# A change to a kernel

A Trainium2 kernel in raw Bass. Each change is traced through the code before it is run; then its result is given, and at the end why.

## The inputs

From the reference program:

~~~python
kernel_name = 'mk_prb_d1_jaxref_r4_01b6f6'
~~~

The reference program's inputs, by name, type and shape:

~~~text
L0_attn_X: float32 [8, 1024, 256]
L0_attn_W_Q: float32 [8, 256, 32]
L0_attn_W_K: float32 [8, 256, 32]
L0_attn_W_V: float32 [8, 256, 32]
L0_attn_W_G: float32 [256, 256]
L0_attn_W_O: float32 [256, 256]
L0_attn_gn_weight: float32 [256]
L0_attn_gn_bias: float32 [256]
L0_ffn_w_gate: float32 [704, 256]
L0_ffn_w_up: float32 [704, 256]
L0_ffn_w_down: float32 [256, 704]
~~~

## The kernel

This version passes the check below. Parts that the changes do not touch are left out, as marked.

~~~python
import math
from contextlib import ExitStack
import numpy as np
import concourse.bass as bass
from concourse import mybir
F32 = mybir.dt.float32
F16 = mybir.dt.float16
BF16 = mybir.dt.bfloat16
F32R = mybir.dt.float32r
ALU = mybir.AluOpType
ACT = mybir.ActivationFunctionType
AX_X = mybir.AxisListType.X
P = 128
B, S, D = 8, 1024, 256
H, HD = 8, 32
G = 2
HG = H // G
F = 704
GW = 256
CHUNKS = S // P
TILES = B * CHUNKS
KD = D // P
KF = -(-F // P)
FL = F - (KF - 1) * P
NW = 2 * F // P
BLOCK = 16
SLOTS = 8
RING = 8
EPS = 1e-5
SCALE_BASE = 128
GROW = 2.0**22 * 16 / 15
LEAST = 2.0**22 * (1 + 2.0**-7)
DOWN = 1 - 2.0**-23
SIX = 6.0 - 2.0**-20
ORDER = [*range(HG), *(HG + (r - 1) % HG for r in range(HG))]
def tables():
# ... lines 37 to 49 left out
    causal = np.tile((np.arange(P)[None, :] >= np.arange(P)[:, None])[:, None, :], (1, G, 1))
    by_head = np.eye(P) - np.kron(np.eye(HG), np.full((HD, HD), 1.0 / HD))
    return dict(cos=by_chunk(cos), sin=by_chunk(sin), causal=causal.reshape(P, G * P), ident=np.eye(P), by_head=by_head)
def block_kernel(nc, x, xT, w_qkvg_d, w_o, gn_d, w_gu_d, w_down_d, cos_d, sin_d, causal_d, ident_d, by_head_d, out):
    x_t = x.rearrange("b s d -> (b s) d")
    out_t = out.rearrange("b s d -> (b s) d")
    with ExitStack() as ctx:
        def sb(name, shape, dt=F32):
            return ctx.enter_context(nc.sbuf_tensor(name, shape, dt))
        def sem(name):
            return ctx.enter_context(nc.semaphore(name))
        w_qkvg = sb("w_qkvg", [P, 8, D])
        w_out = sb("w_out", [P, KD, D])
        w_out_hi = sb("w_out_hi", [P, KD, D], F32R)
        w_out_lo = sb("w_out_lo", [P, KD, D], F32R)
        w_qkvg_hi = sb("w_qkvg_hi", [P, KD, 4 * D], F32R)
        w_qkvg_lo = sb("w_qkvg_lo", [P, KD, 4 * D], F32R)
        w_gu_hi = sb("w_gu_hi", [P, KD, 2 * F], F32R)
        w_gu_lo = sb("w_gu_lo", [P, KD, 2 * F], F32R)
        w_dn_hi = sb("w_dn_hi", [P, KF, D], F32R)
        w_dn_lo = sb("w_dn_lo", [P, KF, D], F32R)
        w_sum = sb("w_sum", [P, 8])
        w_mean = sb("w_mean", [P, 8])
        gn = sb("gn", [P, 2, D])
# ... lines 74 to 85 left out
        NBW = (NW * D + KD * F) // BLOCK
# ... lines 87 to 90 left out
        x_in = sb("x_in", [P, SLOTS, D])
# ... lines 92 to 126 left out
        zT_hi = sb("zT_hi", [P, KD, P], F32R)
# ... lines 128 to 138 left out
        hq = sb("hq", [P, KF * P])
        hT_hi = sb("hT_hi", [P, KF, P], F32R)
        hT_lo = sb("hT_lo", [P, KF - 1, P], F32R)
        y_out = sb("y_out", [P, 2, D])
        bank0 = ctx.enter_context(nc.psum_tensor("bank0", [P, 512], F32))
        bank1 = ctx.enter_context(nc.psum_tensor("bank1", [P, 512], F32))
        quad = ctx.enter_context(nc.psum_tensor("quad", [P, HG + 1, 512], F32))
        bank7 = ctx.enter_context(nc.psum_tensor("bank7", [P, 512], F32))
        bank = [bank0[:, :], bank1[:, :]] + [quad[:, r, :] for r in range(HG + 1)] + [bank7[:, :]]
# ... lines 148 to 154 left out
        b_y = bank[7][:, 0:D]
        b_zT = bank[7][:, D:2 * D]
        b_hT = [bank[2], bank[3]]
        b_out = bank[6][:, 0:D]
        ident_landed = sem("ident_landed")
        by_head_landed = sem("by_head_landed")
        qkvg_landed = sem("qkvg_landed")
# ... lines 162 to 186 left out
        wo_high = sem("wo_high")
        wo_low = sem("wo_low")
# ... lines 189 to 191 left out
        stored = sem("stored")
        x_peak = sem("x_peak")
        masked0 = sem("masked0")
        h_inverted = sem("h_inverted")
        summed = sem("summed")
        rope_sin = sem("rope_sin")
        xT_low = sem("xT_low")
        rope_cos = sem("rope_cos")
        x_stats = sem("x_stats")
# ... lines 201 to 251 left out
        out_ready = sem("out_ready")
# ... lines 253 to 267 left out
        down_l1 = sem("down_l1")
# ... lines 269 to 271 left out
        def exists(t):
            return 0 <= t < TILES
        def kept(t):
            return t % CHUNKS < CHUNKS - 1
        def kept_upto(t):
            return t // CHUNKS * (CHUNKS - 1) + min(t % CHUNKS + 1, CHUNKS - 1)
        def later(t):
            return t % CHUNKS > 0
        def later_upto(t):
            return t // CHUNKS * (CHUNKS - 1) + t % CHUNKS
        def blocks(ap):
            return ap.rearrange("p (b k) -> p b k", k=BLOCK)
        def heads(ap):
            return ap.rearrange("p (h d) -> p h d", d=HD)
        def quarter(r):
            return slice(r * HD, (r + 1) * HD)
        def place(g, r):
            return quarter((r + g) % HG)
        def pairs(ap):
            return ap.rearrange("p (n t) -> p n t", t=2)
        def pieces(ap):
            return ap.rearrange("p (b c) -> p b c", c=GW)
        def tiles(ap):
            return ap.rearrange("p (k c) -> p k c", c=P)
        def spread(ap, k=BLOCK):
            return ap.unsqueeze(2).broadcast_to([P, ap.shape[1], k])
        def bounds(n):
            return PARTS[n], slice(PARTS[n].start // BLOCK, PARTS[n].stop // BLOCK)
        def weight_group(m):
            n, k = divmod(m, 2)
            if n < GU_PARTS:
                cols = GU_COLS[n]
                return w_gu_hi[:, k, cols], w_gu_lo[:, k, cols], lambda b: b[:, 0:cols.stop - cols.start]
            a, z = ((0, 4), (4, KF))[k]
            cols = slice((n - GU_PARTS) * P, (n - GU_PARTS + 1) * P)
            return w_dn_hi[:, a:z, cols], w_dn_lo[:, a:z, cols], lambda b: tiles(b[:, 0:(z - a) * P])
        block = ctx.enter_context(nc.Block())
        @block.sync
        def _(sp):
            def load(t):
                if t >= SLOTS:
                    sp.wait_ge(summed, t - SLOTS + 1)
                if t >= 2:
                    sp.wait_ge(loaded[t % 2], 16 * (t // 2))
                sp.dma_start(x_in[:, t % SLOTS, :], x_t[t * P:(t + 1) * P, :]).then_inc(loaded[t % 2], 16)
            def load_turned(t):
                if t >= SLOTS:
                    sp.wait_ge(x_low, t - SLOTS + 1)
                if t >= 2:
                    sp.wait_ge(xT_loaded[t % 2], 16 * (t // 2))
                sp.dma_start(xT_in[:, t % SLOTS], xT[t]).then_inc(xT_loaded[t % 2], 16)
            def store(t):
                sp.wait_ge(summed, t + 1)
                if t >= 1:
                    sp.wait_ge(stored, 16 * t)
                sp.dma_start(out_t[t * P:(t + 1) * P, :], y_out[:, t % 2, :]).then_inc(stored, 16)
            def load_gate_up(n):
                first, last = PARTS[n].start // D, PARTS[n].stop // D
                sp.dma_start(raw[:, PARTS[n]].rearrange("p (j d) -> p j d", d=D),
                             w_gu_d[:, first:last, :]).then_inc(w_landed[n], 16)
            load(0)
            load_gate_up(0)
            sp.dma_start(by_head[:], by_head_d).then_inc(by_head_landed, 16)
            load_gate_up(1)
            load(1)
            sp.dma_start(w_qkvg[:], w_qkvg_d).then_inc(qkvg_landed, 16)
            load_turned(0)
            load_gate_up(2)
            sp.dma_start(cos[:, 0, :], cos_d[:, 0, :]).then_inc(tables_landed[0], 16)
            sp.dma_start(sin[:, 0, :], sin_d[:, 0, :]).then_inc(tables_landed[0], 16)
            load_turned(1)
            load(2)
            sp.dma_start(causal[:], causal_d).then_inc(mask_landed, 16)
            for k in range(2):
                sp.dma_start(gn[:, k, :], gn_d[k:k + 1, :].broadcast_to([P, D])).then_inc(gn_landed, 16)
            for r in range(KD):
                sp.dma_start(raw[:, PARTS[GU_PARTS + r]], w_down_d[:, r, :]).then_inc(w_landed[GU_PARTS + r], 16)
            sp.dma_start(w_out[:], w_o).then_inc(wo_landed, 16)
            load(3)
            load_turned(2)
            load(4)
            sp.dma_start(cos[:, 1:, :], cos_d[:, 1:, :]).then_inc(tables_landed[1], 16)
            sp.dma_start(sin[:, 1:, :], sin_d[:, 1:, :]).then_inc(tables_landed[1], 16)
            for t in range(5, AHEAD):
                load(t)
            for t in range(3, AHEAD):
                load_turned(t)
            for t in range(TILES):
                if t + AHEAD < TILES:
                    load_turned(t + AHEAD)
                    load(t + AHEAD)
                store(t)
            sp.wait_ge(stored, 16 * TILES)
        @block.gpsimd
        def _(pool):
            pool.memset(power[:], -0.5).then_inc(cleared, 1)
            pool.memset(moments[:], 1.0).then_inc(cleared, 1)
            pool.wait_ge(cleared, 2)
            def step(i):
                if exists(i - 1):
                    t = i - 1
                    pool.wait_ge(h_peak, t + 1)
# ... lines 374 to 382 left out
                if exists(i):
                    t = i
                    pool.wait_ge(rope_cos, t + 1)
                    if t >= 1:
                        pool.wait_ge(kv_ready, kept_upto(t - 1))
                    pool.tensor_tensor(qk[:], qk_cos[:], qk_sin[:], ALU.add).then_inc(rope_add, 1)
                    if i == 0:
                        size(4)
                        divide(4)
                    if i == 1:
                        out_low_parts()
                if exists(i + 1):
                    t = i + 1
                    pool.wait_ge(x_inverted, t + 1)
                    pool.tensor_tensor(blocks(x_quot[:]), blocks(xn[:, t % 2, :]), spread(x_inv[:]), ALU.mult).then_inc(x_divided, 1)
# ... lines 398 to 400 left out
                if exists(i - 1) or exists(i + 2):
# ... lines 402 to 404 left out
                    if exists(t + 3):
                        pool.wait_ge(x_moments, t + 4)
                    pool.tensor_scalar(var_eps[:], moments[:, 1:], EPS, None, ALU.add).then_inc(var_ready, 1)
                    pool.wait_ge(var_ready, t + 4)
                    pool.tensor_tensor(rstd[:, (t + 3) % RING, 0:1 + H], var_eps[:], power[:], ALU.pow).then_inc(rstd_ready, 1)
# ... lines 410 to 426 left out
                if exists(i - 1):
                    t = i - 1
                    pool.wait_ge(y_scaled, t + 1)
                    pool.tensor_tensor(z[:], y_part[:], gate_gn[:, t % 2, 1, :], ALU.add).then_inc(z_ready, 1)
                if exists(i) and exists(i + 1):
                    t = i
# ... lines 433 to 436 left out
            def drain():
                t = TILES - 1
                pool.wait_ge(h_peak, t + 1)
                pool.tensor_scalar(h_scale[:], h_max[:], 1.0 / 6.0, 1e-12, ALU.mult, ALU.max).then_inc(h_scaled, 1)
                pool.wait_ge(h_inverted, t + 1)
                pool.tensor_tensor(blocks(h_quot[:]), blocks(h[:]), spread(h_inv[:]), ALU.mult).then_inc(h_divided, 1)
                pool.wait_ge(gate_silu, t + 1)
                pool.tensor_tensor(gate_gn[:, t % 2, :, :], gate[:].unsqueeze(1).broadcast_to([P, 2, D]), gn[:], ALU.mult).then_inc(gate_scaled, 1)
                pool.wait_ge(y_var, t + 1)
                pool.tensor_scalar(var_eps[:], moments[:, 1:], EPS, None, ALU.add).then_inc(var_ready, 1)
                pool.wait_ge(var_ready, t + 4)
                pool.tensor_tensor(rstd[:, (t + 3) % RING, 0:1 + H], var_eps[:], power[:], ALU.pow).then_inc(rstd_ready, 1)
                pool.wait_ge(rstd_ready, t + 4)
                pool.tensor_tensor(heads(y_gain[:]), heads(gate_gn[:, t % 2, 0, :]), spread(rstd[:, (t + 3) % RING, 1:1 + H], HD), ALU.mult).then_inc(gain_ready, 1)
                pool.wait_ge(y_scaled, t + 1)
                pool.tensor_tensor(z[:], y_part[:], gate_gn[:, t % 2, 1, :], ALU.add).then_inc(z_ready, 1)
            def mean_qkvg(c):
                half = slice(4 * c, 4 * c + 4)
                pool.wait_ge(qkvg_summed, 4 * (c + 1))
                pool.tensor_scalar(w_mean[:, half], w_sum[:, half], -1.0 / D, None, ALU.mult).then_inc(qkvg_mean, 1)
            def centre_qkvg():
                pool.wait_ge(qkvg_mean, 2)
                for j in range(4, 8):
                    pool.tensor_scalar(w_qkvg[:, j, :], w_qkvg[:, j, :], w_mean[:, j:j + 1], None,
                                       ALU.add).then_inc(qkvg_centred[1], 1)
            def size(n):
                cols, at = bounds(n)
                pool.wait_ge(w_scaled[n], 1)
                pool.tensor_scalar(w_scale[:, at], w_max[:, at], 1.0 / 6.0, 1e-12, ALU.mult, ALU.max).then_inc(w_sized, 1)
            def divide(n):
                cols, at = bounds(n)
                pool.wait_ge(w_scaled[n], 3)
                pool.tensor_tensor(blocks(raw[:, cols]), blocks(raw[:, cols]), spread(w_inv[:, at]), ALU.mult).then_inc(w_divided[n], 1)
            def out_low_parts():
                pool.wait_ge(wo_high, 1)
                pool.tensor_tensor(w_out_lo[:], w_out[:], w_out_hi[:].bitcast(F32), ALU.subtract).then_inc(wo_low, 1)
            for i in range(FIRST, 0):
                step(i)
            size(3)
# ... lines 476 to 480 left out
        def _(dve):
            def largest(n):
                cols, at = bounds(n)
                dve.wait_ge(w_landed[n], 16)
                dve.tensor_reduce(w_max[:, at], blocks(raw[:, cols]), AX_X, ALU.max,
                                  apply_absolute_value=True).then_inc(w_scaled[n], 1)
            def invert(n):
                cols, at = bounds(n)
                dve.wait_ge(w_scaled[n], 1)
                dve.reciprocal(w_rec[:, at], w_max[:, at]).then_inc(w_scaled[n], 1)
                dve.wait_ge(w_scaled[n], 2)
                dve.tensor_scalar(w_inv[:, at], w_rec[:, at], SIX, 1e12, ALU.mult, ALU.min).then_inc(w_scaled[n], 1)
            def divide(n):
                cols, at = bounds(n)
                dve.wait_ge(w_scaled[n], 3)
                dve.tensor_tensor(blocks(raw[:, cols]), blocks(raw[:, cols]), spread(w_inv[:, at]), ALU.mult).then_inc(w_divided[n], 1)
            def round_off(n):
                cols, at = bounds(n)
                dve.wait_ge(w_abs, n + 1)
                dve.scalar_tensor_tensor(raw[:, cols], w_magic[:, cols], LEAST, raw[:, cols],
                                         ALU.max, ALU.subtract).then_inc(w_rounded[n], 1)
                dve.wait_ge(w_rounded[n], 1)
                dve.scalar_tensor_tensor(w_grid[:, cols], w_magic[:, cols], LEAST, raw[:, cols],
                                         ALU.max, ALU.subtract).then_inc(w_rounded[n], 1)
                dve.wait_ge(w_rounded[n], 2)
                dve.wait_ge(w_sized, n + 1)
                dve.tensor_tensor(blocks(raw[:, cols]), blocks(w_grid[:, cols]), spread(w_scale[:, at]),
                                  ALU.mult).then_inc(w_rounded[n], 1)
            def low_difference(*groups):
                for m in groups:
                    hi, lo, shaped = weight_group(m)
                    dve.wait_ge(w_high, m + 1)
                    dve.tensor_tensor(lo, shaped(bank[HIGH_BANK[m]]), hi.bitcast(F32), ALU.subtract).then_inc(w_low[m], 1)
            def step(i):
                if exists(i + 1):
# ... lines 516 to 525 left out
                if exists(i - 3):
                    t = i - 3
                    dve.wait_ge(out_ready, t + 1)
                    if t >= 2:
                        dve.wait_ge(stored, 16 * (t - 1))
                    dve.tensor_tensor(y_out[:, t % 2, :], b_out, x_in[:, t % SLOTS, :], ALU.add).then_inc(summed, 1)
                if exists(i):
                    t = i
                    dve.wait_ge(qk_ready, t + 1)
# ... lines 535 to 538 left out
                    dve.wait_ge(xT_high, t + 1)
                    dve.tensor_tensor(xqT_lo[:], tiles(b_xT[:, 0:D]), xqT_hi[:].bitcast(F32), ALU.subtract).then_inc(xT_low, 1)
                    if t <= 1:
                        dve.wait_ge(tables_landed[t], 32)
# ... lines 543 to 655 left out
                    dve.tensor_tensor(probs[:, 2:4, :], quad[:, 2:4, 0:G * P], mask, ALU.mult).then_inc(masked1, 1)
            def residual(t):
                dve.wait_ge(out_ready, t + 1)
                dve.wait_ge(stored, 16 * (t - 1))
                dve.tensor_tensor(y_out[:, t % 2, :], b_out, x_in[:, t % SLOTS, :], ALU.add).then_inc(summed, 1)
            def h_low_part0(t):
                dve.wait_ge(hT_high0, t + 1)
                dve.tensor_tensor(hT_lo[:, 0:3, :], tiles(b_hT[0][:, 0:3 * P]), hT_hi[:, 0:3, :].bitcast(F32),
                                  ALU.subtract).then_inc(hT_low0, 1)
            def h_low_part1(t):
                dve.wait_ge(hT_high1, t + 1)
                dve.tensor_tensor(hT_hi[FL:P, 5, :], b_hT[1][FL:P, 2 * P:3 * P], hT_hi[FL:P, 5, :].bitcast(F32),
                                  ALU.subtract).then_inc(hT_low2, 1)
                dve.tensor_tensor(hT_lo[:, 3:5, :], tiles(b_hT[1][:, 0:2 * P]), hT_hi[:, 3:5, :].bitcast(F32),
                                  ALU.subtract).then_inc(hT_low1, 1)
            def z_low_part(t):
                dve.wait_ge(z_high, t + 1)
                dve.tensor_tensor(zT_lo[:], tiles(b_zT), zT_hi[:].bitcast(F32), ALU.subtract).then_inc(z_low, 1)
            def drain():
                t = TILES - 1
                dve.tensor_tensor(probs[:, 0:2, :], quad[:, 0:2, 0:G * P], mask, ALU.mult).then_inc(masked0, 1)
                z_low_part(t - 1)
                residual(t - 2)
                dve.wait_ge(h_abs, t + 1)
                dve.scalar_tensor_tensor(h_diff[:], h_magic[:], LEAST, h_quot[:], ALU.max, ALU.subtract).then_inc(h_diffed, 1)
                h_low_part0(t - 1)
                dve.wait_ge(squared, t + 1)
                dve.tensor_reduce(moments[:, 2:], heads(y_sq[:]), AX_X, ALU.add).then_inc(y_var, 1)
                h_low_part1(t - 1)
                dve.wait_ge(h_diffed, t + 1)
                dve.scalar_tensor_tensor(h_grid[:], h_magic[:], LEAST, h_diff[:], ALU.max, ALU.subtract).then_inc(h_gridded, 1)
                dve.wait_ge(h_gridded, t + 1)
                dve.tensor_tensor(blocks(hq[:, 0:F]), blocks(h_grid[:]), spread(h_scale[:]), ALU.mult).then_inc(h_quant, 1)
                dve.wait_ge(gain_ready, t + 1)
                dve.tensor_tensor(y_part[:], b_y[:, 0:D], y_gain[:], ALU.mult).then_inc(y_scaled, 1)
                residual(t - 1)
                h_low_part0(t)
                h_low_part1(t)
                z_low_part(t)
                residual(t)
# ... lines 696 to 700 left out
            drain()
        @block.scalar
        def _(act):
            def step(i):
                if exists(i):
                    t = i
                    if i == 2:
                        low_part(9)
                        clear_low_half()
                    act.wait_ge(x_turned, t + 1)
                    act.activation(xqT_hi[:], tiles(b_xT[:, 0:D]), ACT.Copy).then_inc(xT_high, 1)
                    if i == 0:
                        low_part(2, 3)
                        high_part(4, 5)
                        qkvg_high_part(2)
# ... lines 716 to 718 left out
                if exists(i - 2):
                    t = i - 2
                    act.wait_ge(z_turned, t + 1)
                    act.activation(zT_hi[:], tiles(b_zT), ACT.Copy).then_inc(z_high, 1)
                    act.wait_ge(h0_turned, t + 1)
                    act.activation(hT_hi[:, 0:3, :], tiles(b_hT[0][:, 0:3 * P]), ACT.Copy).then_inc(hT_high0, 1)
                    act.wait_ge(h1_turned, t + 1)
                    act.activation(hT_hi[:, 3:6, :], tiles(b_hT[1][:, 0:3 * P]), ACT.Copy).then_inc(hT_high1, 1)
                if exists(i - 1):
                    t = i - 1
                    act.wait_ge(yT_ready, t + 1)
                    act.activation(tiles(yT[:]), quad[:, 2:4, 0:P], ACT.Copy).then_inc(yT_copy, 1)
                    act.wait_ge(h_divided, t + 1)
                    act.activation(h_magic[:], h_quot[:], ACT.Abs, scale=GROW).then_inc(h_abs, 1)
# ... lines 733 to 795 left out
            def z_high_part(t):
                act.wait_ge(z_turned, t + 1)
                act.activation(zT_hi[:], tiles(b_zT), ACT.Copy).then_inc(z_high, 1)
            def h_high_part0(t):
                act.wait_ge(h0_turned, t + 1)
                act.activation(hT_hi[:, 0:3, :], tiles(b_hT[0][:, 0:3 * P]), ACT.Copy).then_inc(hT_high0, 1)
            def h_high_part1(t):
                act.wait_ge(h1_turned, t + 1)
                act.activation(hT_hi[:, 3:6, :], tiles(b_hT[1][:, 0:3 * P]), ACT.Copy).then_inc(hT_high1, 1)
            def drain():
                t = TILES - 1
                z_high_part(t - 1)
                act.wait_ge(h_divided, t + 1)
                act.activation(h_magic[:], h_quot[:], ACT.Abs, scale=GROW).then_inc(h_abs, 1)
                act.wait_ge(yT_ready, t + 1)
                act.activation(tiles(yT[:]), quad[:, 2:4, 0:P], ACT.Copy).then_inc(yT_copy, 1)
                h_high_part0(t - 1)
                act.wait_ge(y_ready, t + 1)
                act.activation(y_sq[:], b_y[:, 0:D], ACT.Square, scale=HD ** -0.5).then_inc(squared, 1)
                h_high_part1(t - 1)
                act.wait_ge(h_quant, t + 1)
                act.activation(hq[:, F:], hq[:, F - FL:F], ACT.Copy).then_inc(h_twice, 1)
                h_high_part0(t)
                h_high_part1(t)
                z_high_part(t)
            def magnitude(n):
                act.wait_ge(w_divided[n], 1)
                act.activation(w_magic[:, PARTS[n]], raw[:, PARTS[n]], ACT.Abs, scale=GROW).then_inc(w_abs, 1)
            def double(n):
                last = slice(PARTS[n].stop - FL, PARTS[n].stop)
                act.wait_ge(w_rounded[n], 3)
                act.activation(w_last[:, n - GU_PARTS, :].rearrange("p (a k) -> p a k", k=FL),
                               raw[:, last].unsqueeze(1).broadcast_to([P, 2, FL]), ACT.Copy).then_inc(w_doubled, 1)
            def high_part(*groups):
                for m in groups:
                    hi, lo, shaped = weight_group(m)
                    act.wait_ge(w_turned, m + 1)
                    act.activation(hi, shaped(bank[HIGH_BANK[m]]), ACT.Copy).then_inc(w_high, 1)
            def low_part(*groups):
                for m in groups:
                    hi, lo, shaped = weight_group(m)
                    act.wait_ge(w_rest, RESTS.index(m) + 1)
                    act.activation(lo, shaped(bank[LOW_BANK[m]]), ACT.Copy).then_inc(w_low[m], 1)
            def clear_low_half():
                for m in (2 * GU_PARTS + 1, 2 * GU_PARTS + 3):
                    act.wait_ge(w_low[m], 1)
                act.activation(w_dn_lo[FL:P, KF - 1, :], w_dn_hi[FL:P, KF - 1, :].bitcast(F32), ACT.Copy,
                               scale=0.0).then_inc(w_cleared, 1)
            def total_qkvg(c):
                act.wait_ge(qkvg_landed, 16)
                for j in range(4 * c, 4 * c + 4):
                    act.activation(w_qkvg[:, j, :], w_qkvg[:, j, :], ACT.Copy,
                                   accum_out=w_sum[:, j:j + 1]).then_inc(qkvg_summed, 1)
            def centre_qkvg():
                act.wait_ge(qkvg_mean, 1)
                for j in range(4):
                    act.activation(w_qkvg[:, j, :], w_qkvg[:, j, :], ACT.Identity, bias=w_mean[:, j:j + 1],
                                   scale=1.0).then_inc(qkvg_centred[0], 1)
            def qkvg_high_part(*groups):
                for m in groups:
                    c, k = divmod(m, KD)
                    act.wait_ge(qkvg_turned, m + 1)
                    act.activation(w_qkvg_hi[:, k, c * 2 * D:(c + 1) * 2 * D], bank[CENTRE_BANK[m]],
                                   ACT.Copy).then_inc(qkvg_high, 1)
            def qkvg_low_part(*groups):
                for m in groups:
                    c, k = divmod(m, KD)
                    act.wait_ge(qkvg_rest, m + 1)
                    act.activation(w_qkvg_lo[:, k, c * 2 * D:(c + 1) * 2 * D], bank[CENTRE_LOW_BANK[m]],
                                   ACT.Copy).then_inc(qkvg_low, 1)
            def out_high_parts():
                act.wait_ge(wo_landed, 16)
                act.activation(w_out_hi[:], w_out[:], ACT.Copy).then_inc(wo_high, 1)
            def load_functions():
                act.wait_ge(cleared, 2)
                act.activation(scratch[:], power[:], ACT.Silu)
            def negate():
                act.wait_ge(ident_landed, 16)
                act.activation(ident_neg[:], ident[:], ACT.Copy, scale=-1.0).then_inc(negated, 1)
            act.dma_start(ident[:], ident_d).then_inc(ident_landed, 16)
            load_functions()
# ... lines 877 to 884 left out
        def _(pe):
            def product(out, hi, lo, w_hi, w_lo, k, start=False, stop=False):
                pe.matmul(out, hi[:, k], w_hi[:, k], start=start, stop=False)
                pe.matmul(out, hi[:, k], w_lo[:, k], start=False, stop=False)
                return pe.matmul(out, lo[:, k], w_hi[:, k], start=False, stop=stop)
            def step(i):
# ... lines 891 to 960 left out
                if exists(i - 2):
# ... lines 962 to 966 left out
                    pe.wait_ge(hT_high0, t + 1)
                    if t >= 1:
                        pe.wait_ge(summed, t)
                    for k in range(3):
                        pe.matmul(b_out, hT_hi[:, k], w_dn_hi[:, k], start=k == 0, stop=False)
                        ins = pe.matmul(b_out, hT_hi[:, k], w_dn_lo[:, k], start=False, stop=False)
                    ins.then_inc(down_h0, 1)
                if exists(i):
                    t = i
# ... lines 976 to 1037 left out
                if exists(i - 2):
                    t = i - 2
                    pe.wait_ge(hT_high1, t + 1)
                    for k in range(3, 5):
                        pe.matmul(b_out, hT_hi[:, k], w_dn_hi[:, k], start=False, stop=False)
                        ins = pe.matmul(b_out, hT_hi[:, k], w_dn_lo[:, k], start=False, stop=False)
                    ins.then_inc(down_h1, 1)
                    pe.wait_ge(hT_low1, t + 1)
                    for k in range(3, 5):
                        pe.matmul(b_out, hT_lo[:, k], w_dn_hi[:, k], start=False, stop=False)
                    pe.matmul(b_out, hT_hi[:, 5], w_dn_hi[:, 5], start=False, stop=False)
                    pe.matmul(b_out, hT_hi[:, 5], w_dn_lo[:, 5], start=False, stop=False).then_inc(down_l1, 1)
                    pe.wait_ge(hT_low0, t + 1)
                    for k in range(3):
                        ins = pe.matmul(b_out, hT_lo[:, k], w_dn_hi[:, k], start=False, stop=False)
                    ins.then_inc(down_l0, 1)
                    if t == 0:
                        pe.wait_ge(wo_low, 1)
                    for k in range(KD):
                        pe.matmul(b_out, zT_hi[:, k], w_out_hi[:, k], start=False, stop=False)
                        ins = pe.matmul(b_out, zT_hi[:, k], w_out_lo[:, k], start=False, stop=False)
                    ins.then_inc(out_high, 1)
                if exists(i):
                    t = i
# ... lines 1062 to 1072 left out
            def turn_z(t):
                pe.wait_ge(z_ready, t + 1)
                for k in range(KD):
                    ins = pe.transpose(b_zT[:, k * P:(k + 1) * P], z[:, k * P:(k + 1) * P], ident[:])
                ins.then_inc(z_turned, 1)
            def turn_h(t):
                for j in range(3):
                    ins = pe.transpose(b_hT[0][:, j * P:(j + 1) * P], hq[:, j * P:(j + 1) * P], ident[:])
                ins.then_inc(h0_turned, 1)
                for j in range(3):
                    ins = pe.transpose(b_hT[1][:, j * P:(j + 1) * P], hq[:, (3 + j) * P:(4 + j) * P], ident[:])
                ins.then_inc(h1_turned, 1)
            def down_first(t):
                pe.wait_ge(hT_high0, t + 1)
                pe.wait_ge(summed, t)
                for k in range(3):
                    pe.matmul(b_out, hT_hi[:, k], w_dn_hi[:, k], start=k == 0, stop=False)
                    ins = pe.matmul(b_out, hT_hi[:, k], w_dn_lo[:, k], start=False, stop=False)
                ins.then_inc(down_h0, 1)
            def down_rest(t):
                pe.wait_ge(hT_high1, t + 1)
                for k in range(3, 5):
                    pe.matmul(b_out, hT_hi[:, k], w_dn_hi[:, k], start=False, stop=False)
                    ins = pe.matmul(b_out, hT_hi[:, k], w_dn_lo[:, k], start=False, stop=False)
                ins.then_inc(down_h1, 1)
                pe.wait_ge(hT_low1, t + 1)
                for k in range(3, 5):
                    pe.matmul(b_out, hT_lo[:, k], w_dn_hi[:, k], start=False, stop=False)
                pe.matmul(b_out, hT_hi[:, 5], w_dn_hi[:, 5], start=False, stop=False)
                pe.matmul(b_out, hT_hi[:, 5], w_dn_lo[:, 5], start=False, stop=False).then_inc(down_l1, 1)
                pe.wait_ge(hT_low0, t + 1)
                for k in range(3):
                    ins = pe.matmul(b_out, hT_lo[:, k], w_dn_hi[:, k], start=False, stop=False)
                ins.then_inc(down_l0, 1)
            def project_out(t):
                pe.wait_ge(z_high, t + 1)
                for k in range(KD):
                    pe.matmul(b_out, zT_hi[:, k], w_out_hi[:, k], start=False, stop=False)
                    ins = pe.matmul(b_out, zT_hi[:, k], w_out_lo[:, k], start=False, stop=False)
                ins.then_inc(out_high, 1)
                pe.wait_ge(z_low, t + 1)
                for k in range(KD):
                    ins = pe.matmul(b_out, zT_lo[:, k], w_out_hi[:, k], start=False, stop=k == KD - 1)
                ins.then_inc(out_ready, 1)
            def drain():
                t = TILES - 1
                for k in range(KD):
                    ins = pe.matmul(b_out, zT_lo[:, k], w_out_hi[:, k], start=False, stop=k == KD - 1)
                ins.then_inc(out_ready, 1)
                turn_z(t - 1)
                pe.wait_ge(masked1, t + 1)
                for g in range(G):
                    for r in range(HG):
                        rows = place(g, r)
                        ins = pe.matmul(b_yT[g][quarter(r), :], state[rows, g * HD:(g + 1) * HD], qT[rows, g, :], start=True, stop=False)
                ins.then_inc(st_ready, 1)
                pe.wait_ge(masked0, t + 1)
                for g in range(G):
                    for r in range(HG):
                        head = (g * HG + r) * HD
                        ins = pe.matmul(b_yT[g][quarter(r), :], val[:, head:head + HD], probs[:, (r + g) % HG, g * P:(g + 1) * P],
                                        start=False, stop=True)
                ins.then_inc(yT_ready, 1)
                turn_h(t - 1)
                pe.wait_ge(yT_copy, t + 1)
                pe.wait_ge(z_low, t)
                for g in range(G):
                    ins = pe.transpose(b_y[:, g * P:(g + 1) * P], yT[:, g * P:(g + 1) * P], ident[:])
                ins.then_inc(y_ready, 1)
                down_first(t - 1)
                down_rest(t - 1)
                project_out(t - 1)
                pe.wait_ge(h_twice, t + 1)
                turn_h(t)
                down_first(t)
                turn_z(t)
                down_rest(t)
                project_out(t)
            def sources(m):
                n, k = divmod(m, 2)
                first = PARTS[n].start
                if n < GU_PARTS:
                    return [raw[:, t * D + k * P:t * D + (k + 1) * P] for t in range(first // D, PARTS[n].stop // D)]
                if k == 0:
                    return [raw[:, first + j * P:first + (j + 1) * P] for j in range(4)]
                return [raw[:, first + 4 * P:first + 5 * P], w_last[:, n - GU_PARTS, :]]
# ... lines 1159 to 1172 left out
            def turn_rest(*groups):
                for m in groups:
                    hi, lo, shaped = weight_group(m)
                    b = bank[LOW_BANK[m]]
                    pe.wait_ge(w_high, m + 1)
                    if m == 2:
                        pe.wait_ge(qkvg_high, 2)
                    if m == 3:
                        pe.wait_ge(qkvg_low, 1)
                    for j, src in enumerate(sources(m)):
                        pe.matmul(b[:, j * P:(j + 1) * P], src, ident[:], start=j == 0, stop=False, is_transpose=True)
                    pe.matmul(shaped(b), ident_neg[:], hi, start=False, stop=True).then_inc(w_rest, 1)
# ... lines 1185 to 1224 left out
AHEAD = 7
FIRST, LAST = -4, 66
GU_COLS = [slice(0, 2 * (F - 2 * GW)), slice(2 * (F - 2 * GW), 2 * (F - GW)), slice(2 * (F - GW), 2 * F)]
GU_PARTS = len(GU_COLS)
PARTS = ([slice(c.start // P * D, c.stop // P * D) for c in GU_COLS]
         + [slice(NW * D + r * F, NW * D + (r + 1) * F) for r in range(KD)])
HIGH_BANK = [6, 7, 6, 7, 6, 7, 6, 7, 6, 6]
LOW_BANK = [4, 0, 2, 3, 6, 7, 6, 7, 6, 6]
CENTRE_BANK = [1, 2, 5, 5]
CENTRE_LOW_BANK = [3, 5, 5, 5]
RESTS = [0, 1, 2, 3, 6, 7, 8, 9]
def layouts(x, w_q, w_k, w_v, w_g, w_o, gn_w, gn_b, w_gate, w_up, w_down):
    rows = lambda w: w.reshape(-1, P, w.shape[-1]).transpose(1, 0, 2)
    heads = lambda w: w.transpose(0, 2, 1).reshape(D, D)
    w_q, w_k = w_q[ORDER], w_k[ORDER]
    w_gu = [w[c * GW:min((c + 1) * GW, F)] for c in (2, 1, 0) for w in (w_gate, w_up)]
    return dict(x=x, xT=x.reshape(TILES, P, KD, P).transpose(0, 3, 2, 1),
                w_qkvg=rows(np.concatenate([heads(w_q), heads(w_k), heads(w_v), w_g.T], 0)), w_o=rows(w_o),
                gn=np.stack([gn_w, gn_b]), w_gu=rows(np.concatenate(w_gu, 0)), w_down=rows(w_down))
_INS = ["L0_attn_X", "L0_attn_W_Q", "L0_attn_W_K", "L0_attn_W_V", "L0_attn_W_G", "L0_attn_W_O",
        "L0_attn_gn_weight", "L0_attn_gn_bias", "L0_ffn_w_gate", "L0_ffn_w_up", "L0_ffn_w_down"]
def kernel(**inputs):
# ... lines 1247 to 1256 left out
    for name, a in arrays.items():
        args.append(nc.dram_tensor(name, a.shape, _mybir.dt.from_np(a.dtype), kind="ExternalInput").ap())
    args.append(nc.dram_tensor("out_0_dram", (B, S, D), _mybir.dt.float32, kind="ExternalOutput").ap())
# ... lines 1260 to 1263 left out
~~~

## The check

Each version is built for the chip and then run in the instruction-level simulator with its race detector on. The run must end, and the outputs must be finite and agree with the reference within bounds. A version can fail by a data race, a semaphore race, a deadlock, NaN or inf, wrong values, a read of memory that it has not written, or a refusal by the build. The simulator fills memory that was never written with NaN and refuses most reads of bytes that still belong to an earlier tile.

## Change 1, to the kernel above

~~~diff
--- before.py
+++ after.py
@@ -60,14 +60,14 @@
             return ctx.enter_context(nc.semaphore(name))
         w_qkvg = sb("w_qkvg", [P, 8, D])
         w_out = sb("w_out", [P, KD, D])
-        w_out_hi = sb("w_out_hi", [P, KD, D], F32R)
-        w_out_lo = sb("w_out_lo", [P, KD, D], F32R)
+        w_out_both = sb("w_out_both", [P, KD, 2, D], F32R)
+        w_out_hi, w_out_lo = w_out_both[:, :, 0, :], w_out_both[:, :, 1, :]
         w_qkvg_hi = sb("w_qkvg_hi", [P, KD, 4 * D], F32R)
         w_qkvg_lo = sb("w_qkvg_lo", [P, KD, 4 * D], F32R)
         w_gu_hi = sb("w_gu_hi", [P, KD, 2 * F], F32R)
         w_gu_lo = sb("w_gu_lo", [P, KD, 2 * F], F32R)
-        w_dn_hi = sb("w_dn_hi", [P, KF, D], F32R)
-        w_dn_lo = sb("w_dn_lo", [P, KF, D], F32R)
+        w_dn_both = sb("w_dn_both", [P, KF, 2, D], F32R)
+        w_dn_hi, w_dn_lo = w_dn_both[:, :, 0, :], w_dn_both[:, :, 1, :]
         w_sum = sb("w_sum", [P, 8])
         w_mean = sb("w_mean", [P, 8])
         gn = sb("gn", [P, 2, D])
@@ -139,6 +139,8 @@
         hq = sb("hq", [P, KF * P])
         hT_hi = sb("hT_hi", [P, KF, P], F32R)
         hT_lo = sb("hT_lo", [P, KF - 1, P], F32R)
+        y_half = sb("y_half", [P, 2, D])
+        y_low = sb("y_low", [P, 2, D])
         y_out = sb("y_out", [P, 2, D])
         bank0 = ctx.enter_context(nc.psum_tensor("bank0", [P, 512], F32))
         bank1 = ctx.enter_context(nc.psum_tensor("bank1", [P, 512], F32))
@@ -155,7 +157,8 @@
         b_y = bank[7][:, 0:D]
         b_zT = bank[7][:, D:2 * D]
         b_hT = [bank[2], bank[3]]
-        b_out = bank[6][:, 0:D]
+        b_out2 = bank[6][:]
+        b_out, b_out_lo = bank[6][:, 0:D], bank[6][:, D:2 * D]
         ident_landed = sem("ident_landed")
         by_head_landed = sem("by_head_landed")
         qkvg_landed = sem("qkvg_landed")
@@ -194,6 +197,8 @@
         masked0 = sem("masked0")
         h_inverted = sem("h_inverted")
         summed = sem("summed")
+        halved = sem("halved")
+        added = sem("added")
         rope_sin = sem("rope_sin")
         xT_low = sem("xT_low")
         rope_cos = sem("rope_cos")
@@ -321,7 +326,7 @@
                     sp.wait_ge(xT_loaded[t % 2], 16 * (t // 2))
                 sp.dma_start(xT_in[:, t % SLOTS], xT[t]).then_inc(xT_loaded[t % 2], 16)
             def store(t):
-                sp.wait_ge(summed, t + 1)
+                sp.wait_ge(added, t + 1)
                 if t >= 1:
                     sp.wait_ge(stored, 16 * t)
                 sp.dma_start(out_t[t * P:(t + 1) * P, :], y_out[:, t % 2, :]).then_inc(stored, 16)
@@ -367,6 +372,12 @@
             pool.memset(power[:], -0.5).then_inc(cleared, 1)
             pool.memset(moments[:], 1.0).then_inc(cleared, 1)
             pool.wait_ge(cleared, 2)
+            def residual(t):
+                pool.wait_ge(summed, t + 1)
+                pool.wait_ge(halved, t + 1)
+                if t >= 2:
+                    pool.wait_ge(stored, 16 * (t - 1))
+                pool.tensor_tensor(y_out[:, t % 2, :], y_half[:, t % 2, :], y_low[:, t % 2, :], ALU.add).then_inc(added, 1)
             def step(i):
                 if exists(i - 1):
                     t = i - 1
@@ -391,6 +402,8 @@
                         divide(4)
                     if i == 1:
                         out_low_parts()
+                if exists(i - 3):
+                    residual(i - 3)
                 if exists(i + 1):
                     t = i + 1
                     pool.wait_ge(x_inverted, t + 1)
@@ -442,6 +455,7 @@
                 pool.tensor_tensor(blocks(h_quot[:]), blocks(h[:]), spread(h_inv[:]), ALU.mult).then_inc(h_divided, 1)
                 pool.wait_ge(gate_silu, t + 1)
                 pool.tensor_tensor(gate_gn[:, t % 2, :, :], gate[:].unsqueeze(1).broadcast_to([P, 2, D]), gn[:], ALU.mult).then_inc(gate_scaled, 1)
+                residual(t - 2)
                 pool.wait_ge(y_var, t + 1)
                 pool.tensor_scalar(var_eps[:], moments[:, 1:], EPS, None, ALU.add).then_inc(var_ready, 1)
                 pool.wait_ge(var_ready, t + 4)
@@ -450,6 +464,8 @@
                 pool.tensor_tensor(heads(y_gain[:]), heads(gate_gn[:, t % 2, 0, :]), spread(rstd[:, (t + 3) % RING, 1:1 + H], HD), ALU.mult).then_inc(gain_ready, 1)
                 pool.wait_ge(y_scaled, t + 1)
                 pool.tensor_tensor(z[:], y_part[:], gate_gn[:, t % 2, 1, :], ALU.add).then_inc(z_ready, 1)
+                residual(t - 1)
+                residual(t)
             def mean_qkvg(c):
                 half = slice(4 * c, 4 * c + 4)
                 pool.wait_ge(qkvg_summed, 4 * (c + 1))
@@ -469,7 +485,7 @@
                 pool.tensor_tensor(blocks(raw[:, cols]), blocks(raw[:, cols]), spread(w_inv[:, at]), ALU.mult).then_inc(w_divided[n], 1)
             def out_low_parts():
                 pool.wait_ge(wo_high, 1)
-                pool.tensor_tensor(w_out_lo[:], w_out[:], w_out_hi[:].bitcast(F32), ALU.subtract).then_inc(wo_low, 1)
+                pool.tensor_tensor(w_out_lo, w_out[:], w_out_hi.bitcast(F32), ALU.subtract).then_inc(wo_low, 1)
             for i in range(FIRST, 0):
                 step(i)
             size(3)
@@ -526,9 +542,10 @@
                 if exists(i - 3):
                     t = i - 3
                     dve.wait_ge(out_ready, t + 1)
+                    dve.wait_ge(halved, t + 1)
                     if t >= 2:
-                        dve.wait_ge(stored, 16 * (t - 1))
-                    dve.tensor_tensor(y_out[:, t % 2, :], b_out, x_in[:, t % SLOTS, :], ALU.add).then_inc(summed, 1)
+                        dve.wait_ge(added, t - 1)
+                    dve.tensor_tensor(y_half[:, t % 2, :], b_out, x_in[:, t % SLOTS, :], ALU.add).then_inc(summed, 1)
                 if exists(i):
                     t = i
                     dve.wait_ge(qk_ready, t + 1)
@@ -656,8 +673,9 @@
                     dve.tensor_tensor(probs[:, 2:4, :], quad[:, 2:4, 0:G * P], mask, ALU.mult).then_inc(masked1, 1)
             def residual(t):
                 dve.wait_ge(out_ready, t + 1)
-                dve.wait_ge(stored, 16 * (t - 1))
-                dve.tensor_tensor(y_out[:, t % 2, :], b_out, x_in[:, t % SLOTS, :], ALU.add).then_inc(summed, 1)
+                dve.wait_ge(halved, t + 1)
+                dve.wait_ge(added, t - 1)
+                dve.tensor_tensor(y_half[:, t % 2, :], b_out, x_in[:, t % SLOTS, :], ALU.add).then_inc(summed, 1)
             def h_low_part0(t):
                 dve.wait_ge(hT_high0, t + 1)
                 dve.tensor_tensor(hT_lo[:, 0:3, :], tiles(b_hT[0][:, 0:3 * P]), hT_hi[:, 0:3, :].bitcast(F32),
@@ -701,6 +719,11 @@
             drain()
         @block.scalar
         def _(act):
+            def second_half(t):
+                act.wait_ge(out_ready, t + 1)
+                if t >= 2:
+                    act.wait_ge(added, t - 1)
+                act.activation(y_low[:, t % 2, :], b_out_lo, ACT.Copy).then_inc(halved, 1)
             def step(i):
                 if exists(i):
                     t = i
@@ -709,6 +732,8 @@
                         clear_low_half()
                     act.wait_ge(x_turned, t + 1)
                     act.activation(xqT_hi[:], tiles(b_xT[:, 0:D]), ACT.Copy).then_inc(xT_high, 1)
+                    if exists(i - 3):
+                        second_half(i - 3)
                     if i == 0:
                         low_part(2, 3)
                         high_part(4, 5)
@@ -804,6 +829,7 @@
                 act.activation(hT_hi[:, 3:6, :], tiles(b_hT[1][:, 0:3 * P]), ACT.Copy).then_inc(hT_high1, 1)
             def drain():
                 t = TILES - 1
+                second_half(t - 2)
                 z_high_part(t - 1)
                 act.wait_ge(h_divided, t + 1)
                 act.activation(h_magic[:], h_quot[:], ACT.Abs, scale=GROW).then_inc(h_abs, 1)
@@ -815,9 +841,11 @@
                 h_high_part1(t - 1)
                 act.wait_ge(h_quant, t + 1)
                 act.activation(hq[:, F:], hq[:, F - FL:F], ACT.Copy).then_inc(h_twice, 1)
+                second_half(t - 1)
                 h_high_part0(t)
                 h_high_part1(t)
                 z_high_part(t)
+                second_half(t)
             def magnitude(n):
                 act.wait_ge(w_divided[n], 1)
                 act.activation(w_magic[:, PARTS[n]], raw[:, PARTS[n]], ACT.Abs, scale=GROW).then_inc(w_abs, 1)
@@ -865,7 +893,7 @@
                                    ACT.Copy).then_inc(qkvg_low, 1)
             def out_high_parts():
                 act.wait_ge(wo_landed, 16)
-                act.activation(w_out_hi[:], w_out[:], ACT.Copy).then_inc(wo_high, 1)
+                act.activation(w_out_hi, w_out[:], ACT.Copy).then_inc(wo_high, 1)
             def load_functions():
                 act.wait_ge(cleared, 2)
                 act.activation(scratch[:], power[:], ACT.Silu)
@@ -967,9 +995,9 @@
                     pe.wait_ge(hT_high0, t + 1)
                     if t >= 1:
                         pe.wait_ge(summed, t)
+                        pe.wait_ge(halved, t)
                     for k in range(3):
-                        pe.matmul(b_out, hT_hi[:, k], w_dn_hi[:, k], start=k == 0, stop=False)
-                        ins = pe.matmul(b_out, hT_hi[:, k], w_dn_lo[:, k], start=False, stop=False)
+                        ins = pe.matmul(b_out2, hT_hi[:, k], w_dn_both[:, k], start=k == 0, stop=False)
                     ins.then_inc(down_h0, 1)
                 if exists(i):
                     t = i
@@ -1039,14 +1067,12 @@
                     t = i - 2
                     pe.wait_ge(hT_high1, t + 1)
                     for k in range(3, 5):
-                        pe.matmul(b_out, hT_hi[:, k], w_dn_hi[:, k], start=False, stop=False)
-                        ins = pe.matmul(b_out, hT_hi[:, k], w_dn_lo[:, k], start=False, stop=False)
+                        ins = pe.matmul(b_out2, hT_hi[:, k], w_dn_both[:, k], start=False, stop=False)
                     ins.then_inc(down_h1, 1)
                     pe.wait_ge(hT_low1, t + 1)
                     for k in range(3, 5):
                         pe.matmul(b_out, hT_lo[:, k], w_dn_hi[:, k], start=False, stop=False)
-                    pe.matmul(b_out, hT_hi[:, 5], w_dn_hi[:, 5], start=False, stop=False)
-                    pe.matmul(b_out, hT_hi[:, 5], w_dn_lo[:, 5], start=False, stop=False).then_inc(down_l1, 1)
+                    pe.matmul(b_out2, hT_hi[:, 5], w_dn_both[:, 5], start=False, stop=False).then_inc(down_l1, 1)
                     pe.wait_ge(hT_low0, t + 1)
                     for k in range(3):
                         ins = pe.matmul(b_out, hT_lo[:, k], w_dn_hi[:, k], start=False, stop=False)
@@ -1054,8 +1080,7 @@
                     if t == 0:
                         pe.wait_ge(wo_low, 1)
                     for k in range(KD):
-                        pe.matmul(b_out, zT_hi[:, k], w_out_hi[:, k], start=False, stop=False)
-                        ins = pe.matmul(b_out, zT_hi[:, k], w_out_lo[:, k], start=False, stop=False)
+                        ins = pe.matmul(b_out2, zT_hi[:, k], w_out_both[:, k], start=False, stop=False)
                     ins.then_inc(out_high, 1)
                 if exists(i):
                     t = i
@@ -1085,21 +1110,19 @@
             def down_first(t):
                 pe.wait_ge(hT_high0, t + 1)
                 pe.wait_ge(summed, t)
+                pe.wait_ge(halved, t)
                 for k in range(3):
-                    pe.matmul(b_out, hT_hi[:, k], w_dn_hi[:, k], start=k == 0, stop=False)
-                    ins = pe.matmul(b_out, hT_hi[:, k], w_dn_lo[:, k], start=False, stop=False)
+                    ins = pe.matmul(b_out2, hT_hi[:, k], w_dn_both[:, k], start=k == 0, stop=False)
                 ins.then_inc(down_h0, 1)
             def down_rest(t):
                 pe.wait_ge(hT_high1, t + 1)
                 for k in range(3, 5):
-                    pe.matmul(b_out, hT_hi[:, k], w_dn_hi[:, k], start=False, stop=False)
-                    ins = pe.matmul(b_out, hT_hi[:, k], w_dn_lo[:, k], start=False, stop=False)
+                    ins = pe.matmul(b_out2, hT_hi[:, k], w_dn_both[:, k], start=False, stop=False)
                 ins.then_inc(down_h1, 1)
                 pe.wait_ge(hT_low1, t + 1)
                 for k in range(3, 5):
                     pe.matmul(b_out, hT_lo[:, k], w_dn_hi[:, k], start=False, stop=False)
-                pe.matmul(b_out, hT_hi[:, 5], w_dn_hi[:, 5], start=False, stop=False)
-                pe.matmul(b_out, hT_hi[:, 5], w_dn_lo[:, 5], start=False, stop=False).then_inc(down_l1, 1)
+                pe.matmul(b_out2, hT_hi[:, 5], w_dn_both[:, 5], start=False, stop=False).then_inc(down_l1, 1)
                 pe.wait_ge(hT_low0, t + 1)
                 for k in range(3):
                     ins = pe.matmul(b_out, hT_lo[:, k], w_dn_hi[:, k], start=False, stop=False)
@@ -1107,8 +1130,7 @@
             def project_out(t):
                 pe.wait_ge(z_high, t + 1)
                 for k in range(KD):
-                    pe.matmul(b_out, zT_hi[:, k], w_out_hi[:, k], start=False, stop=False)
-                    ins = pe.matmul(b_out, zT_hi[:, k], w_out_lo[:, k], start=False, stop=False)
+                    ins = pe.matmul(b_out2, zT_hi[:, k], w_out_both[:, k], start=False, stop=False)
                 ins.then_inc(out_high, 1)
                 pe.wait_ge(z_low, t + 1)
                 for k in range(KD):
~~~

### Trace

1. Diff hunks in order.
- `w_out_both` [P,2,2,256] and `w_dn_both` [P,6,2,256] replace the four hi/lo tensors; the old names become views.
- New `y_half` and `y_low`, each [P,2,256] F32.
- `b_out2` is all of bank 6; `b_out` stays columns 0:256; `b_out_lo` is columns 256:512.
- New semaphores `halved` and `added`.
- SP: `store` waits on `added`.
- Pool: new `residual`, called in `step` for i-3 and in `drain` for 61, 62, 63; `w_out_lo` is written through views.
- DVE: both residuals write `y_half`, after `halved` and `added`.
- Act: new `second_half`, in `step` for i-3 and in `drain` for 61, 62, 63; `w_out_hi` is written through a view.
- PE: hi×hi and hi×lo pairs become one 512-column matmul; the first waits on `halved` too.

2. Is a 512-column matmul legal? `b_out2` is 512 fp32 = 2048 bytes, which is exactly one bank, and the moving operand `w_dn_both[:, k]` is [128,2,256], 512 elements, contiguous. The Trainium skill's PSUM page permits one output of up to one bank. The output is written as [128,512] and the operand as [128,2,256]; element counts and traversal order agree. Whether the builder insists on equal ranks is not printed. This remains a small risk.

3. Which bytes feed the lo half, and are they written first? `weight_group` returns `w_dn_lo[:, a:z, cols]`, a view whose row step becomes 512 elements; partition step and inner contiguity are unaffected. Groups 6 to 9 fill k 0..3 and 4..5 for both column halves through `high_part` and `low_part`. `clear_low_half` zeroes rows 64:128 of `w_dn_lo[:, 5]`. Every merged matmul stands where the old lo matmul stood or one position before it. For `hT_hi[:, 5]`, rows 64:128 hold the low difference, matched with doubled hi weights and zeroed lo weights, after `hT_low1`. DVE emits `hT_low2` before `hT_low1`, so that wait covers both. For `w_out_both`, `if t == 0: pe.wait_ge(wo_low, 1)` precedes the first read, and `wo_low` follows `wo_high`. The waits specific to k=5 and the lo groups are among lines 962 to 966, left out.

4. Accumulation bits: the first matmul, k=0, has `start=True` on all 512 columns, so it clears the bank's bits and sets all of them. Later `b_out2` matmuls add to both halves; `hT_lo` and `zT_lo` matmuls with `b_out` add to columns 0:256 only. The result is lower = hi·hi + lo·hi and upper = hi·lo, whose sum equals the old total. Only `b_out` receives `stop=True`. Does the upper half need it? The skill's PSUM page states that `last_mm` has no observable effect on hardware. The values are right.

5. Does another user hold bank 6 columns 256:512? The setup groups use bank 6; group 9's low part is copied by Act at the head of step 2, before tile 0's `hT_high0`, on which PE waits before opening the new group. In steady state the printed names use bank 7 (`b_y`, `b_zT`), banks 2 and 3 (`b_hT`), and quad 0:4 = banks 2 to 5. The other names are in lines 148 to 154, left out. A second group starting in bank 6 while `b_out` is open would have cleared its bits already, but that alone does not settle every possible use. No printed line uses the upper half.

6. Could DVE and Act read bank 6 together, a bank collision? Act runs `second_half(t)` after `out_ready >= t+1`. DVE waits `halved >= t+1` before reading `b_out`, so it reads after Act has completed. PE opens tile t after `summed >= t` and `halved >= t`, both for tile t-1. Tile 0 has no earlier reader through these paths. All three engines are ordered.

7. Buffers of depth 2. For t=2, DVE waits `added >= 1`: tile 0's `y_half[:,0]` was consumed. Act's `y_low` has the same wait. Pool's write of `y_out[:,0]` waits `stored >= 16`, so tile 0's store is complete; store issue is serialized by `stored >= 16*t`, so the count has one meaning. For t=30, `added >= 29` covers tile 28 and `stored >= 464` covers 29 stores. For t=63, `added >= 62` covers tile 61. `x_in` is still read by DVE, and `load` still waits on `summed`. Closed by `dve.wait_ge(added, t - 1)` and its twins.

8. Semaphore owners: `halved` is incremented only by Act, `added` only by Pool, each once per tile in order: tiles 0..60 in steps 3..63, then three in the drain, total 64. Act's call is inside `exists(i)`, so step 63 gives tile 60 and a later step would give none, which agrees with drain starting at 61. The loop bounds themselves are left out on these engines.

9. Does the new wait chain close a cycle in a step? DVE step i now waits for Act's `second_half(i-3)`, which follows Act's `x_turned` wait for tile i. Is PE's turn of x(i) before `down_first(i-2)`? Yes: that waits `hT_high0`, which Act emits after `x_turned`, so the reverse would already hang. Does x(i)'s turn need DVE work after the residual? `xT_low` follows `xT_high`, so the DVE quantization must precede it; lines 516 to 525, 535 to 538 and the tail of the previous step are unseen. Work on x(i+1) stands at the head of `if exists(i + 1)`, one step ahead, which points to x(i) being ready earlier. No cycle appears in printed lines.

10. Pool step i meets `residual(i-3)` after `rope_cos >= i+1`, which DVE emits after its own residual, so `summed` is already met. Its `stored` wait concerns tile i-5, whose SP iteration needs from the compute engines only `summed >= i-5`, an older `x_low`, and `added` for i-5. SP's later loads now trail `added`, produced in an earlier Pool step without needing later DVE steps. No cycle here.

11. Drain. Act does `second_half(61)` first; PE emits `out_ready` for 61 first. Pool's `residual(61)` then precedes `y_var`, and DVE's residual 61 needs from Pool only `added >= 60`. Act's `second_half(62)` follows `h_twice`, which needs `h_quant(63)`; DVE does that before residual 62. PE finishes `project_out(62)` before waiting on `h_twice`. For 63, PE's `down_first` needs `halved >= 63` and `summed >= 63`, both reached; DVE and Act need `added >= 62`, met by Pool's residual 61. Pool ends with 62 and 63, and SP stores them. The drain ends.

12. New operands: Pool reads and writes SBUF only (`y_half`, `y_low`, `y_out`), so no PSUM access by GpSimd. Act copies PSUM to SBUF fp32. The F32 bitcasts keep element size. SBUF grows by 4 KiB per partition; the total cannot be formed from the printed lines.

13. Weighing: no fault is found in the printed lines. The riskiest new access is Act's read of `b_out_lo` in the bank DVE reads too, closed by `dve.wait_ge(halved, t + 1)` and PE's `halved` wait. Residual risk, in order: an unseen dependency making `x_turned(i)` wait on DVE past its residual (hang), an unseen use of bank 6's upper half, then a builder check on the matmul's ranks. The forecast is a pass.

Verdict before the run: it passes the check (chance of passing: 77 in 100).

### Result

The version passed the check.

## Why change 1 passed

A near version failed with a data race:

~~~text
PsumBankConflict: PSUM bank conflict (core 0): Activation READ(quad) and the earlier DVE READ(quad) both use PSUM bank 6, partitions 0-31, and nothing orders them: the earlier instruction is DVE instruction #117 and engine Activation is only synchronized with DVE instructions through #109.
Prior Instruction I-2816 : DVE TensorTensor wait:S[out_ready]>=1 out=[dt.float32@y_half_set:[[512, 128], [1, 256]]] in=[dt.float32@quad_set+2048:[[2560, 128], [1, 256]], dt.float32@x_in_set:[[2048, 128], [1, 256]]] op=AluOpType.add  update:S[summed]++1
[cut]
~~~

From that version to this one:

~~~diff
--- before.py
+++ after.py
@@ -543,4 +543,5 @@
                     t = i - 3
                     dve.wait_ge(out_ready, t + 1)
+                    dve.wait_ge(halved, t + 1)
                     if t >= 2:
                         dve.wait_ge(added, t - 1)
@@ -673,4 +674,5 @@
             def residual(t):
                 dve.wait_ge(out_ready, t + 1)
+                dve.wait_ge(halved, t + 1)
                 dve.wait_ge(added, t - 1)
                 dve.tensor_tensor(y_half[:, t % 2, :], b_out, x_in[:, t % SLOTS, :], ALU.add).then_inc(summed, 1)
~~~

The easiest place to break was bank 6. Two engines now drain it: Act copies `b_out_lo` (columns 256:512) and DVE adds `b_out` (columns 0:256). Both wait on `out_ready`, which orders each after PE but not against the other. Disjoint columns do not help: the PSUM page states that any two different engines on one bank × quadrant collide, reads against reads included.

`dve.wait_ge(halved, t + 1)` keeps it right. `halved` is incremented only by Act's copy on completion, so DVE reads after Act has finished.

The near version lacks exactly that line, in the step (hunk 1) and in the helper `residual` (hunk 2). Its message names an Activation read and an earlier DVE read of bank 6, partitions 0-31. The printed DVE instruction writes `y_half_set`, waits only `S[out_ready]>=1` and updates `summed`: the residual of tile 0, in the step. The Activation instruction is cut; likely it is `second_half(0)`. The copy of the line in the helper, used for the drain tiles, was not reached by that message.

The other edges also hold: PE reopens the bank after `summed` and `halved` for the previous tile, and `added` guards the two-slot `y_half` and `y_low`.

On a chip. No chip run of this version is shown, and a pass in the simulator leaves that open.

The trace in hindsight. Step 6 decided it: DVE's `halved` wait puts its read of bank 6 after Act's.

One sentence in step 5 is false as written: "No printed line uses the upper half". In the setup, `high_part(4, 5)` copies group 4 from `bank[HIGH_BANK[4]]`, which is bank 6, over all 512 columns. The sentence holds only for the printed steady-state lines before the change. The conclusion is unaffected, because step 5 itself orders the setup groups before tile 0.

The pass settles, for the simulator, the doubts on operand ranks in step 2, bank 6's upper half in step 5 and the cycles in steps 9 and 10; steps 3, 5, 8, 9 and 10 rested partly on left-out lines.

To carry over. When a change gives a second engine a read of a PSUM bank that another engine already reads, check for a wait between the two readers themselves; a shared wait on the producer does not order them, and separate columns of the bank do not keep them apart.
